# A change to a kernel

A Trainium2 kernel in raw Bass. Each change is traced through the code before it is run; then its result is given, and at the end why.

## The inputs

From the reference program:

~~~python
kernel_name = 'mk_decoder_preln_d1_seqx_r2_84d666'
~~~

The reference program's inputs, by name, type and shape:

~~~text
x: float32 [16, 100, 512]
ctx_1024: float32 [16, 722, 512]
L0_attn_WQ: float32 [512, 2048]
L0_attn_bQ: float32 [2048]
L0_attn_WK: float32 [512, 512]
L0_attn_bK: float32 [512]
L0_attn_WV: float32 [512, 2048]
L0_attn_bV: float32 [2048]
L0_attn_WO: float32 [512, 512]
L0_attn_bO: float32 [512]
L0_attn_sink_scalars: float32 [64]
L0_attn_v_nulls: float32 [64, 32]
L0_xattn_Wq: float32 [512, 512]
L0_xattn_bq: float32 [512]
L0_xattn_Wk: float32 [512, 512]
L0_xattn_bk: float32 [512]
L0_xattn_Wv: float32 [512, 512]
L0_xattn_bv: float32 [512]
L0_xattn_Wo: float32 [512, 512]
L0_xattn_bo: float32 [512]
L0_ffn_w_freq_real: float32 [512, 512]
L0_ffn_w_freq_imag: float32 [512, 512]
L0_ffn_bias: float32 [512]
~~~

## The kernel

This version passes the check below. Parts that the changes do not touch are left out, as marked.

~~~python
from contextlib import ExitStack
import numpy as np
import concourse.bass as bass
import concourse.mybir as mybir
F32 = mybir.dt.float32
F32R = mybir.dt.float32r
ALU = mybir.AluOpType
ACT = mybir.ActivationFunctionType
AX = mybir.AxisListType
B, T, D, KV = 16, 100, 512, 722
DH, NH, NBR = 32, 16, 4
CC = D // 128
BRANCHES = [(16, 0), (128, 16), (128, 0), (256, 144)]
LIVE = [br for br, (high, low) in enumerate(BRANCHES) if low < T]
NL = len(LIVE)
assert LIVE == list(range(NL)) and NL == NBR - 1
# ... lines 17 to 19 left out
RMS_EPS = float(np.finfo(np.float32).eps)
# ... lines 21 to 26 left out
    def count(self, per, k):
        n = self.const * per + k
        return n if self.reg is None else self.reg * (self.factor * per) + n
def need(eng, sem, value):
    if not isinstance(value, int) or value > 0:
        eng.wait_ge(sem, value)
def settle(eng):
    eng.nop(nofuse=True)
class Order:
    def __init__(self, eng, sem):
        self.eng, self.sem, self.n = eng, sem, 0
    def mark(self, ins):
        ins.then_inc(self.sem, 1)
        self.n += 1
        return self.n
# ... lines 42 to 52 left out
def row_stats(dve, order, x, stats, mv, done):
    order.after(order.mark(dve.bn_stats(stats, x)))
    order.after(order.mark(dve.bn_aggr(mv, stats)))
    dve.tensor_scalar(mv[:, 1:2], mv[:, 1:2], LN_EPS, None, ALU.add).then_inc(done, 1)
FOLDS = ("pp", "mp", "pm", "mm")
EVEN, BETWEEN, ODD = slice(0, D // 2 + 1), slice(1, D // 2), slice(D // 2 + 1, D)
class Early:
    def __init__(self, nc, A, ctx):
        self.signs_in, self.w_in = (ctx.enter_context(nc.semaphore(n)) for n in ("early_signs_in", "early_w_in"))
        self.fold_in = [ctx.enter_context(nc.semaphore(f"early_fold_in{c}")) for c in range(CC)]
        with ExitStack() as below:
            sb = lambda n, s: below.enter_context(nc.sbuf_tensor("early_" + n, s, F32))
# ... lines 65 to 68 left out
    def load(self, sp):
        A = self.A
        sp.dma_start(self.signs[:, :, :, :], A["fold_signs"]).then_inc(self.signs_in, 16)
        for c in range(CC):
            rows = slice(128 * c, 128 * c + 128)
# ... lines 74 to 79 left out
def self_program(nc, A, early, x1_dram, y3_dram):
    NQ = NL * D
# ... lines 82 to 85 left out
    HK = 4
    CAP = HK * NL
    RING = NH * NL * T // D
    SV = 2
    with ExitStack() as ctx:
        sb = lambda n, s, d=F32: ctx.enter_context(nc.sbuf_tensor("sa_" + n, s, d))
        ps = lambda n, s: ctx.enter_context(nc.psum_tensor("sa_" + n, s, F32))
        sem = lambda n: ctx.enter_context(nc.semaphore("sa_" + n))
        heads = lambda t, n: t.rearrange("p (h d) -> p h d", h=n)
        WqkH, WqkL = sb("WqkH", [128, CC, NQK], F32R), sb("WqkL", [128, CC, NQK], F32R)
        WvH, WvL = sb("WvH", [128, CC, SV * D], F32R), sb("WvL", [128, CC, SV * D], F32R)
        Wv, WO = sb("Wv", [128, CC, (NBR - SV) * D]), sb("WO", [128, CC, D])
        ident = sb("ident", [128, 128])
        cos, sin = sb("cos", [T, DH // 2]), sb("sin", [T, DH // 2])
        bias_qk, bias_o = sb("bias_qk", [T, NQK]), sb("bias_o", [T, D])
        bv3, vn3, es3, k3, r3, cb = (sb(n, [128, CC]) for n in ("bv3", "vn3", "es3", "k3", "r3", "cb"))
        bvl = sb("bvl", [128, NL, CC])
        xin, xn = sb("xin", [T, D]), sb("xn", [T, D])
        xres_all, x1_all = sb("xres", [T + 1, D]), sb("x1", [T + 1, D])
        xres, x1 = xres_all[0:T, :], x1_all[0:T, :]
        stats, mv, rstd = sb("stats", [T, 6]), sb("mv", [T, 2]), sb("rstd", [T, 1])
        xT = sb("xT", [128, CC, T])
        xTh, xTl = sb("xTh", [128, CC, T], F32R), sb("xTl", [128, CC, T], F32R)
        xsum, out3 = sb("xsum", [128, CC, B]), sb("out3", [128, CC, B])
        qk, rq, ss = sb("qk", [T, NQK]), sb("rq", [T, NQK]), sb("ss", [T, HEADS])
        minus_half, step = sb("minus_half", [T, HEADS]), sb("step", [1, 1])
        tmp = sb("tmp", [T, HEADS * DH // 2])
# ... lines 113 to 120 stand in the diff
        x_in, xres_in, x1_out = sem("x_in"), sem("xres_in"), sem("x1_out")
        setup_in = sem("setup_in")
        ident_in, bias_in, bulk_in = sem("ident_in"), sem("bias_in"), sem("bulk_in")
        dve_order, pool_order = sem("dve_order"), sem("pool_order")
        staged = [sem(f"staged{r}") for r in range(RING)]
        hi_made, lo_made = sem("hi_made"), sem("lo_made")
        sink_steps, null_weights, null_values = sem("sink_steps"), sem("null_weights"), sem("null_values")
        xn_ready, y3_ready, y3_mm, y3_out = (sem(n) for n in ("xn_ready", "y3_ready", "y3_mm", "y3_out"))
        var_ready, rstd_ready, ss_ready, norm_ready = (sem(n) for n in ("var_ready", "rstd_ready", "ss_ready", "norm_ready"))
        xT_mm, xT_hi, xT_copy, xT_lo, sum_ready = (sem(n) for n in ("xT_mm", "xT_hi", "xT_copy", "xT_lo", "sum_ready"))
        v3_mm, out3_ready = sem("v3_mm"), sem("out3_ready")
        qk_mm, qk_ready, sq_ready, roped = sem("qk_mm"), sem("qk_ready"), sem("sq_ready"), sem("roped")
# ... lines 133 to 141 stand in the diff
        QKU = len(UNITS)
        UNITS += [(A["WV"], piece(n), WvH, WvL, c, piece(n)) for n in range(SV) for c in range(CC)]
        stage = [E[:, :, :, :].rearrange("p h n q -> p (h n q)")[:, piece(u)] for u in range(RING)]
        null = slice(96, T + 1)
        NULLS = T + 1 - 96
        row = rb[null, :, :].rearrange("p n q -> p (n q)")
        null_bias = [xres_all[null, :], x1_all[null, :], row[:, 0:D]]
        sinks0, tanh0, exp0 = (row[:, D + 64 * n:D + 64 * n + NH * NL] for n in range(3))
        BIAS = [
            (bias_qk[:, 0:NQ], A["bQ"][0:1, 0:NQ].broadcast_to((T, NQ))),
            (bias_qk[:, NQ:NQK], A["bK"][0:1, :].broadcast_to((T, D))),
            (cos[:, :], A["cos"]), (sin[:, :], A["sin"]),
        ]
        SETUP = [
            (bv3[:, :], A["bV_cols"][:, NL * CC:]),
            (vn3[:, :], A["v_nulls_cols"][:, NL * CC:]),
            (es3[:, :], A["sinks_cols"][:, NL * CC:]),
            (sinks0, A["sinks"][0:1, 0:NL * NH].broadcast_to((NULLS, NL * NH))),
            (V[null, :, :].rearrange("p n d -> p (n d)"), A["v_nulls"][0:1, 0:NQ].broadcast_to((NULLS, NQ))),
        ]
        SETUP += [(t, A["bV"][0:1, D * n:D * n + D].broadcast_to((NULLS, D))) for n, t in enumerate(null_bias)]
        SETUP += [(bvl[:, n, :], A["bV_cols"][:, CC * n:CC * n + CC]) for n in range(NL)]
        BULK = [(Wv[:, c, :], A["WV"][128 * c:128 * c + 128, SV * D:]) for c in range(CC)]
# ... lines 165 to 176 stand in the diff
            body(At(0), cur=True, prev=False, nxt=True, far=True)
            body(At(1), cur=True, prev=True, nxt=True, far=True)
            for n in range(2, B - 2):
                body(At(n), cur=True, prev=True, nxt=True, far=True)
            body(At(B - 2), cur=True, prev=True, nxt=True, far=False)
            body(At(B - 1), cur=True, prev=True, nxt=False, far=False)
            body(At(B), cur=False, prev=True, nxt=False, far=False)
        def batch_of(dram, b, n):
            i = b.const + n if b.reg is None else b.reg + (b.const + n)
            return dram[bass.ds(i, 1)].rearrange("o t d -> (o t) d")
        @block.sync
        def _(sp):
            sp.dma_start(xin[:, :], A["x"][0]).then_inc(x_in, 16)
            sp.dma_start(ident[:, :], A["ident"]).then_inc(ident_in, 16)
            for u, (w, cols, _, _, c, _) in enumerate(UNITS):
                if u >= RING:
                    sp.wait_ge(hi_made, u - RING + 1)
                    sp.wait_ge(lo_made, u - RING + 1)
                sp.dma_start(stage[u % RING], w[128 * c:128 * c + 128, cols]).then_inc(staged[u % RING], 16)
            def body(b, cur, prev, nxt, far):
                if far:
                    need(sp, xn_ready, b.count(1, 2))
# ... lines 199 to 202 left out
                if prev:
                    if b.const == 1:
                        sp.wait_ge(null_values, NL)
                    need(sp, x1_ready, b.count(1, -1))
# ... lines 207 to 210 left out
                    sp.wait_ge(x1_ready, b.count(1, 0))
# ... lines 212 to 218 left out
        def _(pool):
            order = Order(pool, pool_order)
            order.mark(pool.memset(minus_half[:, :], -0.5))
# ... lines 222 to 225 left out
            def nulls():
                pool.wait_ge(setup_in, 16 * len(SETUP))
                pool.drain()
                for n in range(NL):
                    need(pool, null_values, n)
                    pool.tensor_tensor(V[null, n, :], V[null, n, :], null_bias[n], ALU.subtract).then_inc(null_values, 1)
                pool.wait_ge(null_values, NL)
            def body(b, cur, prev, nxt, far):
                bn = b.next()
                def mask(g):
                    pool.wait_ge(e_ready, b.count(NH, 4 * g + 4))
                    order.mark(pool.tensor_tensor(step[:, :], minus_half[0:1, 0:1], minus_half[0:1, 0:1], ALU.mult))
                    for br in LIVE:
                        high, low = BRANCHES[br]
                        part = E[0:T, 4 * g:4 * g + 4, br, :]
                        windows = [(-low, 1)] + ([(high - 1, -1)] if high < T else [])
                        for base, sign in windows:
# ... lines 243 to 248 left out
                            else:
                                order.mark(ins)
# ... lines 251 to 278 left out
        def _(act):
            def highs(units):
                for u in units:
                    _, _, high, _, c, to = UNITS[u]
                    act.wait_ge(staged[u % RING], 16 * (u // RING + 1))
                    act.activation(high[:, c, to], stage[u % RING], ACT.Copy).then_inc(hi_made, 1)
            def null_exps():
                act.wait_ge(setup_in, 16 * len(SETUP))
                act.activation(tanh0, sinks0, ACT.Tanh).then_inc(sink_steps, 1)
                act.activation(r3[:, :], es3[:, :], ACT.Tanh).then_inc(sink_steps, 1)
                act.wait_ge(sink_steps, 2)
                act.activation(exp0, tanh0, ACT.Exp).then_inc(sink_steps, 1)
                act.activation(es3[:, :], r3[:, :], ACT.Exp).then_inc(sink_steps, 1)
                act.wait_ge(sink_steps, 4)
                act.wait_ge(lo_made, len(UNITS))
                for br in range(NL):
                    w = exp0[:, NH * br:NH * br + NH].unsqueeze(2).broadcast_to((NULLS, NH, T))
                    act.activation(E[null, :, br, :], w, ACT.Copy).then_inc(null_weights, 1)
            def body(b, cur, prev, nxt, far):
                bn = b.next()
                def value(br):
# ... lines 300 to 316 stand in the diff
                    if cur and g == 1:
                        value(2)
                    if cur:
                        act.wait_ge(hT_mm, b.count(QC // 4, g + 1))
                        act.activation(qkTh[:, 4 * g:4 * g + 4, :], heads(pp[:, hT_bank(g), 0:4 * T], 4),
                                       ACT.Copy).then_inc(hT_hi, 1)
                    if nxt and g == 1:
                        act.wait_ge(xT_mm, bn.count(1, 1))
                        act.activation(xTh[:, :, :], heads(pt[:, 0:CC * T], CC), ACT.Copy).then_inc(xT_hi, 1)
                if nxt and not cur:
                    highs(range(2, 3 * CC))
                for g in range(QB + 1):
                    if nxt and not cur and 0 < g < QB:
                        highs(range((g + 1) * CC + CC, (g + 2) * CC + CC))
                    if cur and g < NH // 4:
                        for h in range(4 * g, 4 * g + 4):
                            act.wait_ge(s_mm, b.count(NH, h + 1))
                            act.activation(E[0:T, h, :, :], heads(pq[0:T, h % 4, 0:NL * T], NL), ACT.Exp).then_inc(e_ready, 1)
                    if nxt and g:
                        n = g - 1
                        if n == 0:
                            need(act, hT_mm, bn.count(QC // 4, 0))
                        act.wait_ge(qk_ready, bn.count(QB, g))
                        act.activation(rq[:, D * n:D * n + D], qk[:, D * n:D * n + D], ACT.Square).then_inc(sq_ready, 1)
                if nxt and not cur:
                    null_exps()
            each_batch(act, body)
        @block.vector
        def _(dve):
            order = Order(dve, dve_order)
            then = lambda ins: order.after(order.mark(ins))
            def lows(units):
                for u in units:
                    _, _, high, low, c, to = UNITS[u]
# ... lines 351 to 361 stand in the diff
                then(dve.tensor_tensor(cb[:, :], cb[:, :], bvl[:, 2, :], ALU.add))
                then(dve.tensor_scalar(cb[:, :], cb[:, :], 1.0 / NBR, None, ALU.mult))
                dve.wait_ge(sink_steps, 4)
                then(dve.tensor_tensor(k3[:, :], es3[:, :], vn3[:, :], ALU.mult))
                then(dve.scalar_tensor_tensor(k3[:, :], bv3[:, :], float(T), k3[:, :], ALU.mult, ALU.add))
                then(dve.tensor_scalar(r3[:, :], es3[:, :], float(T), float(NBR), ALU.add, ALU.mult))
                then(dve.reciprocal(r3[:, :], r3[:, :]))
            half = DH // 2
            seg = lambda t, n: heads(t[:, D * n:D * n + D], NH)
            cos3, sin3 = (t[:, :].unsqueeze(1).broadcast_to((T, NH, half)) for t in (cos, sin))
            ta, tb = (heads(tmp[:, NH * half * n:NH * half * (n + 1)], NH) for n in range(2))
            def body(b, cur, prev, nxt, far):
                bn = b.next()
                def rope(n):
                    q, r = seg(qk, n), seg(rq, n)
                    even, odd = q[:, :, 0:DH:2], q[:, :, 1:DH:2]
                    first, second = r[:, :, 0:half], r[:, :, half:DH]
                    dve.wait_ge(norm_ready, bn.count(QB, n + 1))
                    then(dve.tensor_tensor(q, q, ss[:, NH * n:NH * n + NH].unsqueeze(2).broadcast_to((T, NH, DH)), ALU.mult))
                    order.mark(dve.tensor_tensor(ta, odd, sin3, ALU.mult))
                    whole = order.mark(dve.tensor_tensor(first, even, cos3, ALU.mult))
                    order.mark(dve.tensor_tensor(tb, odd, cos3, ALU.mult))
                    turned = order.mark(dve.tensor_tensor(second, even, sin3, ALU.mult))
                    order.after(whole)
                    order.mark(dve.tensor_tensor(first, first, ta, ALU.subtract))
# ... lines 387 to 392 left out
                def normalised(n):
                    need(dve, xT_mm, n)
# ... lines 395 to 405 left out
                def squares(n):
# ... lines 407 to 409 left out
                    if n < NL:
                        then(ins)
                        ins = dve.tensor_scalar(part, part, 1.0 / DH, RMS_EPS, ALU.mult, ALU.add)
                    ins.then_inc(ss_ready, 1)
                def turned():
                    dve.wait_ge(xT_hi, bn.count(1, 1))
                    dve.tensor_copy(xT[:, :, :], heads(pt[:, 0:CC * T], CC)).then_inc(xT_copy, 1)
                    dve.wait_ge(xT_copy, bn.count(1, 1))
                    dve.tensor_tensor(xTl[:, :, :], xT[:, :, :], xTh[:, :, :].bitcast(F32), ALU.subtract).then_inc(xT_lo, 1)
                def summed():
                    at = bn.const if bn.reg is None else bn.reg + bn.const
                    dve.tensor_reduce(xsum[:, :, bass.ds(at, 1)], xT[:, :, :], AX.X, ALU.add).then_inc(sum_ready, 1)
                if nxt and not cur:
# ... lines 423 to 427 left out
                    lows(range(2, CC))
                    lows(range(CC, 2 * CC))
                    dve.wait_ge(bias_in, 16 * len(BIAS))
                    biased(0)
                    lows(range(2 * CC, 3 * CC))
                    squares(0)
                    biased(1)
                    lows(range(3 * CC, 4 * CC))
                    squares(1)
                    biased(2)
                    lows(range(QKU, QKU + 2))
                    squares(2)
                    biased(3)
                    lows(range(QKU + 2, QKU + CC))
                    squares(3)
                    rope(0)
                    lows(range(QKU + CC, len(UNITS)))
                    rope(1)
                    statistics(1)
                    summed()
# ... lines 448 to 462 stand in the diff
                if prev:
                    dve.wait_ge(num_used, b.count(NL, 2 - NL))
                    order.mark(dve.tensor_tensor(rb[:, 0, :], rb[:, 0, :], rb[:, 1, :], ALU.add))
                    dve.wait_ge(num_used, b.count(NL, 0))
                    order.after(order.n)
                    dve.tensor_tensor(rb[:, 0, :], rb[:, 0, :], rb[:, 2, :], ALU.add).then_inc(ctx_ready, 1)
                if cur:
                    low(2)
                    low(3)
                if nxt:
                    turned()
                if prev:
                    need(dve, x1_out, b.count(16, -16))
                    dve.wait_ge(xres_in, b.count(16, 0))
                    dve.wait_ge(y_mm, b.count(1, 0))
                    dve.tensor_tensor(x1[:, :], pw[0:T, :], xres[:, :], ALU.add).then_inc(x1_ready, 1)
                if not (cur or nxt or far):
                    dve.wait_ge(y3_mm, 1)
                    dve.tensor_tensor(xn[0:B, :], pp[0:B, 0, :], bias_o[0:B, :], ALU.add).then_inc(y3_ready, 1)
                if nxt:
                    summed()
                    biased(0)
                    biased(1)
                    squares(0)
                    biased(2)
                    squares(1)
                    biased(3)
                    squares(2)
                    squares(3)
                    rope(0)
                if far:
                    statistics(b.const + 2)
                if nxt:
                    rope(1)
                if cur and not nxt:
                    each = lambda t: t[:, :].unsqueeze(2).broadcast_to((128, CC, B))
                    dve.wait_ge(v3_mm, 1)
                    then(dve.tensor_tensor(out3[:, :, :], pw[:, 0:CC * B].rearrange("p (c b) -> p c b", c=CC),
# ... lines 501 to 509 stand in the diff
                if far:
                    normalised(b.const + 2)
                if cur and not prev:
                    constants()
                order.finish()
            each_batch(dve, body)
        @block.tensor
        def _(pe):
            pe.wait_ge(ident_in, 16)
            def value(br):
                for c in range(CC):
                    if br < SV:
                        last = split3(pe, pp[0:T, v_bank(br), :], xTh[:, c, :], xTl[:, c, :],
                                      WvH[:, c, piece(br)], WvL[:, c, piece(br)], c == 0, c == CC - 1)
                    else:
                        last = pe.matmul(pp[0:T, v_bank(br), :], xT[:, c, :], Wv[:, c, piece(br - SV)],
                                         start=c == 0, stop=c == CC - 1)
                last.then_inc(v_mm, 1)
            def body(b, cur, prev, nxt, far):
                bn = b.next()
                def turn(g):
                    pe.wait_ge(roped, b.count(QB, g + 1))
                    if g == 0:
                        pe.wait_ge(v_ready, b.count(NL, 2))
                    elif g == 2:
                        pe.wait_ge(v_ready, b.count(NL, 3))
                    else:
                        pe.wait_ge(hT_lo, b.count(QC // 4, (g + 1) // 2))
                    for i in range(4):
# ... lines 539 to 557 stand in the diff
                    if not prev:
                        pe.wait_ge(bulk_in, 16 * len(BULK))
                    value(2)
# ... lines 561 to 567 stand in the diff
                if cur:
# ... lines 569 to 575 stand in the diff
                    last.then_inc(y_mm, 1)
                if not (cur or nxt or far):
                    pe.wait_ge(out3_ready, 1)
                    pe.wait_ge(v_ready, NL * B)
                    for c in range(CC):
                        last = pe.matmul(pp[0:B, 0, :], out3[:, c, :], WO[:, c, :], start=c == 0, stop=c == CC - 1)
                    last.then_inc(y3_mm, 1)
                if cur:
                    pe.wait_ge(hT_lo, b.count(QC // 4, QC // 4))
                for n in range(QB):
                    if cur:
                        for h in range(4 * n, 4 * n + 4):
                            if h < 4:
                                need(pe, num_used, b.count(NL, 0))
                            else:
                                pe.wait_ge(e_ready, b.count(NH, h - 3))
                            rows, g = slice(DH * (h % 4), DH * (h % 4) + DH), h // 4
                            q = lambda t: t[rows, g:NL * 4:4, :]
                            k = lambda t: t[rows, NL * 4 + g, :]
                            split3(pe, heads(pq[0:T, h % 4, 0:NL * T], NL), k(qkTh), k(qkTl), q(qkTh), q(qkTl),
                                   True, True).then_inc(s_mm, 1)
                    if nxt:
# ... lines 598 to 603 left out
                        cols = slice(D * n, D * n + D)
                        for c in range(CC):
                            last = split3(pe, pp[0:T, qk_bank(n), :], xTh[:, c, :], xTl[:, c, :],
                                          WqkH[:, c, cols], WqkL[:, c, cols], c == 0, c == CC - 1)
                        last.then_inc(qk_mm, 1)
                if cur and not nxt:
                    pe.wait_ge(sum_ready, B)
                    pe.wait_ge(x1_ready, b.count(1, 0))
                    for o in range(CC):
                        for c in range(CC):
                            at = NQ - SV * D + 128 * o
                            last = pe.matmul(pw[:, B * o:B * o + B], Wv[:, c, at:at + 128], xsum[:, c, :],
                                             start=c == 0, stop=c == CC - 1)
                    last.then_inc(v3_mm, 1)
                if nxt:
                    for br in range(SV):
                        if not cur:
                            pe.wait_ge(lo_made, QKU + CC * br + CC)
                        pe.wait_ge(qk_ready, bn.count(QB, QB - 1 + br))
                        value(br)
                if cur:
                    pe.wait_ge(v_ready, b.count(NL, NL))
                    pe.wait_ge(masked, b.count(1, 1))
# ... lines 627 to 649 stand in the diff
    def __init__(self, i):
        self.i = i
        self.rest = i == 12
        self.g, self.t = divmod(i, 3)
        self.rows = 4 * self.REST if self.rest else 128
        self.dims = 128 if self.rest else 2 * DH
    def blocks(self):
        if self.rest:
            return [(DH * g, slice(self.REST * g, self.REST * (g + 1)), 3 * DH, g, slice(T - self.REST, T))
                    for g in range(4)]
        out = []
        for n in range(2):
            h = self.t + n
            lo, hi = max(128 * self.t, T * h), min(128 * self.t + 128, T * h + T)
            out.append((DH * n, slice(lo - 128 * self.t, hi - 128 * self.t), DH * h, self.g, slice(lo - T * h, hi - T * h)))
        return out
def cross_program(nc, A, early, x1_dram, y3_dram, out_dram):
    NT = 13
    STEPS = [[Tile(i) for i in range(NT)][2 * s:2 * s + 2] for s in range(7)]
    TILES = [t for s in STEPS for t in s]
# ... lines 670 to 675 left out
    SLICES = [(half, kind, n) for half in range(2) for kind, n in
              [("K", g) for g in range(4)] + [("V", 3 * half + k) for k in range(3)]]
# ... lines 678 to 683 left out
    with ExitStack() as ctx:
        sb = lambda n, s, d=F32: ctx.enter_context(nc.sbuf_tensor("ca_" + n, s, d))
        ps = lambda n, s: ctx.enter_context(nc.psum_tensor("ca_" + n, s, F32))
        sem = lambda n: ctx.enter_context(nc.semaphore("ca_" + n))
        chunks = lambda t, n: t.rearrange("p (c d) -> p c d", c=n)
        KH, K32, KL, V = [None, None], [None, None], [None, None], [None, None]
        def own(p):
            KH[p] = sb(f"KH{p}", [128, CC, KV], F32R)
            with ExitStack() as below:
                K32[p] = below.enter_context(nc.sbuf_tensor(f"ca_K32{p}", [128, CC, KV], F32))
            KL[p] = sb(f"KL{p}", [128, CC, KV], F32R)
            V[p] = sb(f"V{p}", [128, KC, D])
# ... lines 696 to 698 left out
        S = [sb(f"S{r}", [128, KV]) for r in range(SLOTS)]
# ... lines 700 to 702 left out
        folded, spread = early.fold["pp"], early.fold["mp"]
        WkH, WkL, WvH, WvL = (sb(n, [128, CC, D], F32R) for n in ("WkH", "WkL", "WvH", "WvL"))
        WqT, WoT = sb("WqT", [128, CC, D]), sb("WoT", [128, CC, D])
        ident = sb("ident", [128, 128])
# ... lines 707 to 715 left out
        REST = Tile.REST
# ... lines 717 to 731 left out
        NUM, DEN = 0, 2 * T
# ... lines 733 to 756 left out
        y_mm, x2_ready, x2f_ready, f_mm, out_ready = (
            sem(n) for n in ("y_mm", "x2_ready", "x2f_ready", "f_mm", "out_ready"))
        SETUP = [(ident[:, :], A["ident"]), (tail_keys[:, :], A["tail_keys"]),
# ... lines 760 to 762 left out
                 (bias_o[:, :], A["xbo"][0:1, :].broadcast_to((T, D))),
                 (bias_f[:, :], A["ffn_bias"][0:1, :].broadcast_to((T, D)))]
# ... lines 765 to 827 left out
        def _(sp):
            def load_context(b, half):
                k0, kn = HALVES[half]
                i = b.const + 1 if b.reg is None else b.reg * b.factor + (b.const + 1)
                for piece in range(2):
                    need(sp, ctx_hi, b.next().count(4, 2 * half + piece - 1))
                    need(sp, ctx_lo, b.next().count(4, 2 * half + piece - 1))
                    src = A["ctxT"][bass.ds(i, 1), 256 * piece:256 * piece + 256, k0:k0 + kn]
                    sp.dma_start(raw[:, piece, :, 0:kn], src.rearrange("o (c p) k -> p (o c) k", p=128)).then_inc(ctx_in[piece], 16)
            def rest_queries(b):
                sp.wait_ge(zeroed, 4)
                need(sp, s_mm, b.count(NT, 0))
# ... lines 840 to 852 left out
            def body(b, par, tiles, prev, nxt):
# ... lines 854 to 858 left out
                if nxt:
                    need(sp, x1T_mm, b.count(1, 1))
# ... lines 861 to 879 left out
        def _(pool):
            for i in range(B):
                pool.dma_start(x1_dram[i], y3_dram[i:i + 1, :].broadcast_to((T, D)),
# ... lines 883 to 886 left out
            order.mark(pool.memset(minus_half[:, :], -0.5))
            order.mark(pool.memset(minus_one[:, :], -1.0))
# ... lines 889 to 896 left out
            def context_low(bn, piece):
                kn, cs = HALVES[piece // 2][1], slice(2 * (piece % 2), 2 * (piece % 2) + 2)
# ... lines 899 to 903 left out
            def shifts(tb, tp, t):
                r, rows = ring(t, tp), slice(0, t.rows)
# ... lines 906 to 908 left out
            def weights(tb, tp, t):
                r, rows = ring(t, tp), slice(0, t.rows)
# ... lines 911 to 914 left out
            def inverse(tb, tp, t):
                r, k, rows = ring(t, tp), slot(tb, t), slice(0, t.rows)
                ob, oi = slot_before(tb, t)
                need(pool, o_mm, parts_done(ob, Tile(oi)))
# ... lines 919 to 922 left out
            def scales(done):
                order.after(order.mark(pool.tensor_scalar(rstd[:, :], squares[:, :], 1.0 / D, LN_EPS, ALU.mult, ALU.add)))
                order.after(order.mark(pool.tensor_tensor(rstd[:, :], rstd[:, :], minus_half[:, :], ALU.pow)))
                pool.tensor_tensor(center[:, :], away[:, :], rstd[:, :], ALU.mult).then_inc(done, 1)
            def place_output(tb, tp, t):
# ... lines 928 to 930 left out
                if n == 0:
                    need(pool, y_mm, tb.count(1, 0))
                pool.wait_ge(o_kept, tb.count(GROUPS, n + 1))
                pool.tensor_tensor(ctxT[:, n, :], NR[:, 0, :], NR[:, 1, :], ALU.mult).then_inc(ot_ready, 1)
            def query_low(bn):
                pool.drain()
                for h in range(4):
                    rows, cols = slice(DH * h, DH * h + DH), slice(T * h, T * h + T)
                    pool.wait_ge(q_hi, bn.count(4, h + 1))
                    need(pool, q_lo, bn.count(4, h))
# ... lines 941 to 989 left out
        def _(pe):
# ... lines 991 to 997 left out
            for c in range(CC):
                pe.wait_ge(spread_ready, c + 1)
                for k in range(CC):
                    last = pe.matmul(acc[:, k, :], early.dft[:, c, 128 * k:128 * k + 128], spread[:, c, :],
# ... lines 1002 to 1007 left out
            def project(bn, pn, n):
# ... lines 1009 to 1012 left out
                need(pe, kv_out, bn.count(NSL, n - 1))
                cH, cL = context_of(bn, half)
                for c in range(CC):
                    if kind == "K":
                        cols = slice(128 * k, 128 * k + 128)
                        last = split3(pe, pF[:, n % 2, 0:kn], WkH[:, c, cols], WkL[:, c, cols],
                                      cH[:, c, 0:kn], cL[:, c, 0:kn], c == 0, c == CC - 1)
                    else:
                        keys = slice(KEY0[k] - k0, KEY0[k] - k0 + 128)
# ... lines 1022 to 1024 left out
            def transposed(x, done):
                for c in range(CC):
                    last = pe.transpose(pX[:, T * c:T * c + T], x[:, 128 * c:128 * c + 128], ident[0:T, 0:T])
                last.then_inc(done, 1)
            def score(tb, tp, t):
# ... lines 1030 to 1036 left out
                need(pe, s_ready, tb.count(NT, t.i))
                parts = [(slice(0, 512 - SPLIT), slice(SPLIT, 512)), (slice(512 - SPLIT, KV), slice(512, KV + SPLIT))]
                for keys, cols in parts:
# ... lines 1040 to 1042 left out
                    else:
                        rows = slice(128 * t.t, 128 * t.t + 128)
# ... lines 1045 to 1047 left out
            def weights_T(tb, tp, t):
                pe.wait_ge(p_ready, tb.count(NT, t.i + 1))
                need(pe, pt_ready, tb.count(NT, t.i))
                for k in range(KC):
                    last = pe.transpose(pT[:, 128 * k:128 * k + t.rows],
                                        S[slot(tb, t)][0:t.rows, KEY0[k]:KEY0[k] + 128], ident[0:t.rows, 0:t.rows])
                last.then_inc(pt_mm, 1)
            def rest_values(tb, tp, t):
# ... lines 1056 to 1059 left out
                pe.matmul(pO[3 * DH:128, DEN:DEN + n], rZ[0:n, r:r + 1].broadcast_to((n, DH)), ident[0:n, 0:n],
                          start=True, stop=True)
                for g in range(4):
                    at = NUM + REST * g
                    for k in range(KC):
                        last = pe.matmul(pO[3 * DH:128, at:at + REST], V[tp][:, k, 128 * g + 3 * DH:128 * g + 128],
                                         PT[t.i % 2][:, k, REST * g:REST * g + REST], start=k == 0, stop=k == KC - 1)
                last.then_inc(o_mm, 1)
            def strip_order(sizes):
                at, order = {}, []
                for n, (strip, columns) in enumerate(sizes):
                    for k in range(KC):
                        order.append((at.get(strip, 0), n, k))
                        at[strip] = at.get(strip, 0) + columns
                return [(n, k) for _, n, k in sorted(order)]
            def values(one, two):
# ... lines 1076 to 1081 left out
                need(pe, o_kept, tb.count(GROUPS, sum(x.t == 2 for x in TILES[:t.i])))
# ... lines 1083 to 1085 left out
                for tb, tp, t, (_, cols, to, g, q) in blocks:
                    r, at = slot(tb, t), T * (g % 2)
                    pe.matmul(pO[to:to + DH, DEN + at + q.start:DEN + at + q.stop],
                              rZ[:, r:r + 1].broadcast_to((128, DH)), ident[:, cols], start=True, stop=True)
                for n, k in strip_order([(x[2], x[4].stop - x[4].start) for _, _, _, x in blocks]):
                    tb, tp, t, (_, cols, to, g, q) = blocks[n]
                    at = T * (g % 2)
                    last = pe.matmul(pO[to:to + DH, NUM + at + q.start:NUM + at + q.stop],
                                     V[tp][:, k, 128 * g + to:128 * g + to + DH], PT[t.i % 2][:, k, cols],
# ... lines 1095 to 1097 left out
            def body(b, par, tiles, prev, nxt):
                bn = b.next()
                for s in range(7):
# ... lines 1101 to 1107 left out
                    if s == 5 and prev:
# ... lines 1109 to 1112 left out
                        pe.matmul(pX[0:T, :], ident[0:T, 0:T], x2[:, :], start=False, stop=True).then_inc(f_mm, 1)
# ... lines 1114 to 1126 left out
                    if s == 2 and tiles and not prev:
                        pe.wait_ge(q_ready, bn.count(CC, CC))
                        for c in range(CC):
                            ins = pe.matmul(pX[0:T, :], bv[:, c:c + 1].broadcast_to((128, T)), WoT[:, c, :],
                                            start=c == 0, stop=c == CC - 1)
                        ins.then_inc(bias_mm, 1)
                    if s == 2 and prev:
# ... lines 1134 to 1139 left out
                        pe.matmul(pX[0:T, :], ident[0:T, 0:T], x2[:, :], start=False, stop=True).then_inc(y_mm, 1)
# ... lines 1141 to 1156 left out
        def _(act):
            act.wait_ge(early.w_in, 16 * len(WSPLIT))
            for u, (wh, _, c) in enumerate(WSPLIT):
                act.activation(wh[:, c, :], early.staged[u][:, :], ACT.Copy).then_inc(w_hi, 1)
            for c in range(CC):
                act.wait_ge(spread_mm, c + 1)
                act.activation(spread[:, c, :], acc[:, CC + c, :], ACT.Copy).then_inc(spread_ready, 1)
# ... lines 1164 to 1166 left out
            def context_high(bn, piece):
                kn, cs = HALVES[piece // 2][1], slice(2 * (piece % 2), 2 * (piece % 2) + 2)
# ... lines 1169 to 1172 left out
                act.activation(high[:, cs, 0:kn], raw[:, piece % 2, :, 0:kn], ACT.Copy).then_inc(ctx_hi, 1)
            def keep(bn, pn, n):
                half, kind, k = slice_of(bn, n)
                act.wait_ge(kv_mm, bn.count(NSL, n + 1))
                if kind == "V":
                    scale = tail_keys[:, 0:1] if k == KC - 1 else 1.0
                    act.activation(V[pn][:, k, :], pF[:, n % 2, :], ACT.Copy, scale=scale).then_inc(kv_out, 1)
# ... lines 1180 to 1184 left out
                act.activation(KH[pn][:, k, k0:k0 + kn], whole, ACT.Copy).then_inc(k_hi, 1)
            def exps_left(tb, tp, t):
                r, rows = ring(t, tp), slice(0, t.rows)
# ... lines 1188 to 1192 left out
                need(act, rz_ready, ob.count(NT, oi + 1))
                act.activation(top[r][rows, :], top[r][rows, :], ACT.Exp, bias=shift[rows, r:r + 1],
                               scale=SCALE, accum_out=Z[rows, r:r + 1]).then_inc(z_ready, 1)
            def exps(tb, tp, t):
                r, rows = ring(t, tp), slice(0, t.rows)
# ... lines 1198 to 1201 left out
            def keep_scores(tb, tp, t):
                ob, oi = slot_before(tb, t)
                need(act, pt_mm, ob.count(NT, oi + 1))
                act.wait_ge(s_mm, tb.count(NT, t.i + 1))
                act.activation(S[slot(tb, t)][0:t.rows, :], scores[0:t.rows, :], ACT.Copy).then_inc(s_ready, 1)
            def keep_weights_T(tb, tp, t):
                need(act, o_mm, tb.count(PARTS, 2 * (t.i - t.i % 2)))
                act.wait_ge(pt_mm, tb.count(NT, t.i + 1))
                act.activation(PT[t.i % 2][:, :, 0:t.rows], chunks(pT[:, 0:KC * 128], KC)[:, :, 0:t.rows],
                               ACT.Copy).then_inc(pt_ready, 1)
            def keep_output(tb, tp, t):
# ... lines 1213 to 1215 left out
                need(act, ot_ready, tb.count(GROUPS, n))
# ... lines 1217 to 1221 left out
                act.activation(out, src, ACT.Copy).then_inc(o_kept, 1)
            def first_total(bn):
                act.wait_ge(x_in, bn.count(16, 16))
                need(act, xn2_ready, bn.count(1, -2))
                need(act, out_ready, bn.count(1, -2))
                act.activation(pX[0:T, :], xin[:, :], ACT.Copy, accum_out=total[:, 0:1]).then_inc(total1_ready, 1)
# ... lines 1228 to 1234 left out
            def body(b, par, tiles, prev, nxt):
                bn, pn = b.next(), 1 - par
                for s in range(7):
# ... lines 1238 to 1247 left out
                    if s == (5 if tiles else 2) and nxt:
                        need(act, s_mm, b.count(NT, NT - 1 if tiles else 0))
                        act.wait_ge(q_ready, bn.count(CC, CC))
                        for h in range(4):
                            rows = slice(DH * h, DH * h + DH)
                            act.activation(QH[rows, :, T * h:T * h + T], qT[rows, :, :], ACT.Copy).then_inc(q_hi, 1)
# ... lines 1254 to 1265 left out
                    if s == 1 and nxt:
                        act.wait_ge(x1T_mm, bn.count(1, 1))
                        act.activation(xT[:, :, :], chunks(pX[:, 0:CC * T], CC), ACT.Copy).then_inc(x1T_ready, 1)
# ... lines 1269 to 1287 left out
                    if s == 0 and not tiles and nxt:
                        for c in range(CC):
                            act.wait_ge(M_mm, c + 1)
                            act.activation(M[:, c, :], acc[:, c, :], ACT.Copy, scale=1.0 / D).then_inc(M_ready, 1)
                    for x in slices(s, 1, b, par, tiles, nxt):
                        keep(*x)
                    if s == 2 and prev:
                        act.wait_ge(y_mm, b.count(1, 0))
                        act.activation(x2[:, :], pX[0:T, :], ACT.Copy, accum_out=total[:, 0:1]).then_inc(x2_ready, 1)
                    if s == 1 and tiles:
                        act.wait_ge(rq_in, b.count(64, 64))
                        act.activation(RH[:, :], R32[:, :], ACT.Copy).then_inc(r_hi, 1)
# ... lines 1300 to 1304 left out
                    if s == 4 and prev:
                        act.wait_ge(x2T_mm, b.count(1, 1))
                        act.activation(xT[:, :, :], chunks(pX[:, 0:CC * T], CC), ACT.Copy).then_inc(x2T_ready, 1)
# ... lines 1308 to 1313 left out
                    if s == 6 and prev:
                        act.wait_ge(f_mm, b.count(1, 0))
                        act.activation(x2[:, :], pX[0:T, :], ACT.Copy).then_inc(out_ready, 1)
# ... lines 1317 to 1320 left out
        def _(dve):
# ... lines 1322 to 1324 left out
            for c in range(CC):
                dve.wait_ge(early.fold_in[c], 16 * (len(FOLDS) + 1))
                done = {0: order.mark(dve.tensor_scalar(folded[:, c, EVEN], folded[:, c, EVEN], signs[:, c, 0, 0:1],
                                                        None, ALU.mult))}
                for f in (1, 2, 3):
                    for kind in range(2):
# ... lines 1331 to 1333 left out
                        ins = dve.scalar_tensor_tensor(
                            folded[:, c, cols], fold[FOLDS[f]][:, c, cols], signs[:, c, f, kind:kind + 1],
                            folded[:, c, cols], ALU.mult, ALU.add)
                        done[kind] = order.mark(ins)
# ... lines 1338 to 1345 left out
            def first_context_low(bn, piece):
                kn, cs = HALVES[piece // 2][1], slice(2 * (piece % 2), 2 * (piece % 2) + 2)
# ... lines 1348 to 1351 left out
            def first_query_low():
                dve.wait_ge(zeroed, 4)
                for h in range(4):
                    rows, cols = slice(DH * h, DH * h + DH), slice(T * h, T * h + T)
# ... lines 1356 to 1358 left out
            def body(b, par, tiles, prev, nxt):
                bn, pb = b.next(), b.next(-1)
                for s in range(7):
# ... lines 1362 to 1366 left out
                    for tb, tp, t in cur:
                        r, rows = ring(t, tp), slice(0, t.rows)
                        ob, oi = before(tb, t, RING)
                        need(dve, z_ready, ob.count(NT, oi + 1))
                        dve.wait_ge(s_ready, tb.count(NT, t.i + 1))
                        dve.max(top[r][rows, 0:8], S[slot(tb, t)][rows, :]).then_inc(peaked, 1)
                    for k in range(TOPK // 8):
                        for tb, tp, t in cur:
                            r, rows = ring(t, tp), slice(0, t.rows)
                            if k:
# ... lines 1377 to 1380 left out
                                n_of[t.i] = order.mark(dve.max(top[r][rows, 8 * k:8 * k + 8], W[r][rows, :]))
                        for tb, tp, t in cur:
                            r, rows = ring(t, tp), slice(0, t.rows)
                            eight = top[r][rows, 8 * k:8 * k + 8]
                            if k == 0:
                                ob, oi = before(tb, t, RING)
                                need(dve, p_ready, ob.count(NT, oi + 1))
# ... lines 1388 to 1394 left out
                            else:
                                n_of[t.i] = order.mark(ins)
# ... lines 1397 to 1420 left out
def kernel(**inputs):
# ... lines 1422 to 1443 left out
    arrays = {
        "cos": f32(np.cos(rope)), "sin": f32(np.sin(rope)), "ident": np.eye(128, dtype=np.float32),
# ... lines 1446 to 1467 left out
~~~

## The check

Each version is built for the chip and then run in the instruction-level simulator with its race detector on. The run must end, and the outputs must be finite and agree with the reference within bounds. A version can fail by a data race, a semaphore race, a deadlock, NaN or inf, wrong values, a read of memory that it has not written, or a refusal by the build. The simulator fills memory that was never written with NaN and refuses most reads of bytes that still belong to an earlier tile.

## Change 1, to the kernel above

~~~diff
--- before.py
+++ after.py
@@ -113,8 +113,8 @@
         qkTh, qkTl = sb("qkTh", [128, QC, T], F32R), sb("qkTl", [128, QC, T], F32R)
         E = sb("E", [128, NH, NL, T])
         V = sb("V", [T + 1, NL, D])
-        pick = sb("pick", [T + 1, 64 + DH])
-        rden, rb = sb("rden", [128, T]), sb("rb", [128, NL, CC * T])
+        fours = sb("fours", [T + 1, DH])
+        rb = sb("rb", [128, NL, CC * T])
         ctxT = rb[:, 0, :].rearrange("p (c q) -> p c q", c=CC)
         pp, pq = ps("pp", [128, 2, 512]), ps("pq", [128, 4, 512])
         pt, pw = ps("pt", [128, 512]), ps("pw", [128, 512])
@@ -133,9 +133,9 @@
         v_mm, v_ready = sem("v_mm"), sem("v_ready")
         hT_mm, hT_hi, hT_lo = sem("hT_mm"), sem("hT_hi"), sem("hT_lo")
         s_mm, e_ready, masked = sem("s_mm"), sem("e_ready"), sem("masked")
-        den_mm, rden_ready, rb_mm, rb_ready = sem("den_mm"), sem("rden_ready"), sem("rb_mm"), sem("rb_ready")
+        den_mm, den_ready = sem("den_mm"), sem("den_ready")
         num_mm, num_used, ctx_ready = sem("num_mm"), sem("num_used"), sem("ctx_ready")
-        pick_ready, y_mm, x1_ready = sem("pick_ready"), sem("y_mm"), sem("x1_ready")
+        fours_ready, y_mm, x1_ready = sem("fours_ready"), sem("y_mm"), sem("x1_ready")
         piece = lambda n: slice(D * n, D * n + D)
         UNITS = [(A["WQ"] if n < NL else A["WK"], piece(n if n < NL else 0), WqkH, WqkL, c, piece(n))
                  for n in range(QB) for c in range(CC)]
@@ -165,12 +165,7 @@
         BULK += [(WO[:, :, :], A["WO"].rearrange("(c p) o -> p c o", p=128)),
                  (bias_o[:, :], A["bO"][0:1, :].broadcast_to((T, D)))]
         v_bank, qk_bank, hT_bank = (lambda br: br % 2), (lambda n: n % 2), (lambda g: (1, 1, 0, 1)[g])
-        def picker(c):
-            return pick[:, 64:64 + DH] if c == 0 else pick[:, DH - 1 - c:2 * DH - 1 - c]
-        def spread(c, k):
-            at = DH * k + c
-            return ident[DH * k:DH * k + DH, at:at + 1].broadcast_to((DH, DH))
-        rb_bank = [pq[:, 3, T:T + CC * T], pt[:, 0:CC * T], pw[:, 0:CC * T]]
+        den_bank = [pq[:, 3, T:T + CC * T], pt[:, 0:CC * T], pw[:, 0:CC * T]]
         block = ctx.enter_context(nc.Block())
         def each_batch(eng, body):
             body(At(-1), cur=False, prev=False, nxt=True, far=True)
@@ -300,17 +295,12 @@
                     act.wait_ge(v_mm, b.count(NL, br + 1))
                     act.activation(V[0:T, br, :], pp[0:T, v_bank(br), :], ACT.Copy).then_inc(v_ready, 1)
                 if cur:
-                    need(act, num_mm, b.count(HK, 0))
+                    need(act, num_mm, b.count(NL * HK, 0))
                     if not prev:
                         act.wait_ge(null_values, NL)
                         act.wait_ge(null_weights, NL)
                     value(0)
                     value(1)
-                if prev:
-                    need(act, y_mm, b.count(1, -1))
-                    for n in range(NL):
-                        act.wait_ge(rb_mm, b.count(HK * NL, HK * (n + 1 - NL)))
-                        act.activation(rb[:, n, :], rb_bank[n], ACT.Copy).then_inc(rb_ready, 1)
                 if nxt and not cur:
                     highs(range(2))
                 for g in range(QC // 4):
@@ -351,11 +341,6 @@
                     dve.wait_ge(hi_made, u + 1)
                     dve.tensor_tensor(low[:, c, to], stage[u % RING], high[:, c, to].bitcast(F32),
                                       ALU.subtract).then_inc(lo_made, 1)
-            def picks():
-                then(dve.memset(pick[:, 0:64 + CAP], 0.0))
-                order.mark(dve.memset(pick[:, DH - 1:DH], float(NBR)))
-                order.mark(dve.memset(pick[:, 64:65], float(NBR)))
-                dve.memset(pick[:, 64 + CAP:64 + DH], float(NBR)).then_inc(pick_ready, 1)
             def constants():
                 dve.wait_ge(setup_in, 16 * len(SETUP))
                 then(dve.tensor_tensor(cb[:, :], bvl[:, 0, :], bvl[:, 1, :], ALU.add))
@@ -448,15 +433,18 @@
                     rope(2)
                     rope(3)
                     normalised(1)
-                    picks()
+                    dve.memset(fours[:, :], float(NBR)).then_inc(fours_ready, 1)
                     order.finish()
                     return
                 if cur:
                     low(0)
                 if prev:
-                    dve.wait_ge(num_mm, b.count(HK, 0))
+                    need(dve, y_mm, b.count(1, -1))
                     for n in range(NL):
-                        dve.wait_ge(rb_ready, b.count(NL, n + 1 - NL))
+                        dve.wait_ge(den_mm, b.count(NL * HK, HK * (n + 1 - NL)))
+                        dve.reciprocal(rb[:, n, :], den_bank[n]).then_inc(den_ready, 1)
+                        dve.wait_ge(num_mm, b.count(NL * HK, HK * (n + 1 - NL)))
+                        dve.wait_ge(den_ready, b.count(NL, n + 1 - NL))
                         dve.tensor_tensor(rb[:, n, :], pq[:, n, 0:CC * T], rb[:, n, :], ALU.mult).then_inc(num_used, 1)
                 if cur:
                     low(1)
@@ -501,9 +489,6 @@
                                            each(k3), ALU.add))
                     then(dve.tensor_tensor(out3[:, :, :], out3[:, :, :], each(r3), ALU.mult))
                     dve.tensor_tensor(out3[:, :, :], out3[:, :, :], each(cb), ALU.add).then_inc(out3_ready, 1)
-                if cur:
-                    dve.wait_ge(den_mm, b.count(HK, HK))
-                    dve.reciprocal(rden[:, :], pq[:, 3, 0:T]).then_inc(rden_ready, 1)
                 if nxt:
                     rope(2)
                     rope(3)
@@ -539,19 +524,6 @@
                         last = pe.transpose(pp[:, hT_bank(g), T * i:T * i + T],
                                             rq[:, 128 * (4 * g + i):128 * (4 * g + i) + 128], ident[0:T, 0:T])
                     last.then_inc(hT_mm, 1)
-                if prev:
-                    pe.wait_ge(rden_ready, b.count(1, 0))
-                    if not cur:
-                        pe.wait_ge(out3_ready, 1)
-                    settle(pe)
-                    for n in range(NL):
-                        for g in range(CC):
-                            for k in range(HK):
-                                rows = slice(DH * k, DH * k + DH)
-                                last = pe.matmul(rb_bank[n][rows, T * g:T * g + T], spread(NL * g + n, k),
-                                                 rden[rows, :], start=True, stop=True)
-                                if g == CC - 1:
-                                    last.then_inc(rb_mm, 1)
                 if cur:
                     turn(0)
                     pe.wait_ge(v_ready, b.count(NL, 1))
@@ -561,7 +533,7 @@
                     turn(1)
                 if nxt:
                     pe.wait_ge(xn_ready, bn.count(1, 1))
-                    need(pe, rb_ready, b.count(NL, 0))
+                    need(pe, den_ready, b.count(NL, 0))
                     for c in range(CC):
                         last = pe.transpose(pt[:, T * c:T * c + T], xn[:, 128 * c:128 * c + 128], ident[0:T, 0:T])
                     last.then_inc(xT_mm, 1)
@@ -569,7 +541,7 @@
                     turn(2)
                     turn(3)
                 if prev:
-                    pe.wait_ge(rb_ready, b.count(NL, 0))
+                    pe.wait_ge(den_ready, b.count(NL, 0))
                     pe.wait_ge(ctx_ready, b.count(1, 0))
                     for c in range(CC):
                         last = pe.matmul(pw[0:T, :], ctxT[:, c, :], WO[:, c, :], start=c == 0, stop=c == CC - 1)
@@ -627,23 +599,22 @@
                     if not prev:
                         pe.wait_ge(null_values, NL)
                         pe.wait_ge(null_weights, NL)
-                        pe.wait_ge(pick_ready, 1)
-                    for c in range(CAP):
-                        g, n = divmod(c, NL)
-                        for k in range(HK):
-                            last = pe.matmul(pq[DH * k:DH * k + DH, 3, 0:T], picker(c), E[0:T + 1, HK * g + k, n, :],
-                                             start=c == 0, stop=c == CAP - 1)
-                            if c == CAP - 1:
-                                last.then_inc(den_mm, 1)
-                    for c in range(CAP):
-                        g, n = divmod(c, NL)
-                        for k in range(HK):
-                            h = HK * g + k
-                            last = pe.matmul(pq[DH * k:DH * k + DH, n, T * g:T * g + T],
-                                             V[0:T + 1, n, DH * h:DH * h + DH], E[0:T + 1, h, n, :],
-                                             start=True, stop=True)
-                            if c == CAP - 1:
-                                last.then_inc(num_mm, 1)
+                        pe.wait_ge(fours_ready, 1)
+                    for n in range(NL):
+                        for g in range(CC):
+                            for k in range(HK):
+                                last = pe.matmul(den_bank[n][DH * k:DH * k + DH, T * g:T * g + T], fours[:, :],
+                                                 E[0:T + 1, HK * g + k, n, :], start=True, stop=True)
+                                if g == CC - 1:
+                                    last.then_inc(den_mm, 1)
+                        for g in range(CC):
+                            for k in range(HK):
+                                h = HK * g + k
+                                last = pe.matmul(pq[DH * k:DH * k + DH, n, T * g:T * g + T],
+                                                 V[0:T + 1, n, DH * h:DH * h + DH], E[0:T + 1, h, n, :],
+                                                 start=True, stop=True)
+                                if g == CC - 1:
+                                    last.then_inc(num_mm, 1)
             each_batch(pe, body)
 class Tile:
     REST = 4 * T - 3 * 128
~~~

### Trace

1. The hunks in order.
- Buffers: `pick` and `rden` are removed. `fours` is new, shape [T+1, DH] = [101, 32]. `rb` stays.
- Semaphores: `rden_ready`, `rb_mm`, `rb_ready` and `pick_ready` are removed. `den_ready` and `fours_ready` are new.
- `picker` and `spread` are removed. `rb_bank` becomes `den_bank`: n=0 is `pq` bank 3 columns 100..499, n=1 is `pt` columns 0..399, n=2 is `pw` columns 0..399.
- ACT: the threshold on `num_mm` scales by NL*HK = 12. The copies of PSUM into `rb` are removed.
- DVE: `picks()` becomes a memset of `fours`. The prev section gains reciprocals of `den_bank[n]` into `rb`. The old reciprocal into `rden` is removed.
- PE: the spread block is removed with its waits `rden_ready`, `out3_ready` (when not cur) and `settle`. Waits on `rb_ready` become `den_ready`. The end of a cur body writes the denominators straight into `den_bank`, interleaved with the numerators.

2. Operand legality. `fours[:, :]` is a stationary operand of 101 rows by 32 columns, and `E[0:T + 1, h, n, :]` is 101 by 100. The output starts at partition 32k and runs for 100 columns. Bank 3 ends at column 500 of 512, so each output fits one bank. `dve.reciprocal(rb[:, n, :], den_bank[n])` has one PSUM fp32 input and an SBUF output. The following product reads `pq` and `rb`, so only one input is in PSUM. All are legal. Space shrinks.

3. Values. `fours` holds NBR = 4, so each denominator output is 4 times the sum over 101 keys, repeated on the 32 rows of head 4g+k. The numerator for head 4g+k is in rows 32k.. and columns 100g.., the same place. The quotient agrees with the old pick, reciprocal and spread. Every matmul has `start=True` and none accumulates, so clearing a bank's bits costs nothing.

4. Counts. Per batch, `den_mm` and `num_mm` each rise by 4 for each n, 12 in total. In body At(1) the DVE waits `b.count(12, 4*(n-2))` = 4, 8, 12. In At(2) it is 16, 20, 24, and in At(16) 184, 188, 192. Sixteen batches give 192. `den_ready` rises 3 per batch, and the DVE waits 1, 2, 3 at At(1). PE waits 3 there, which is 48 at At(16). ACT waits `num_mm` at 12 before it overwrites V for batch 1. These agree.

5. Could the new order hang? In At(1), DVE runs `low(0)` and then the reciprocals. Those need `den_mm` and `num_mm` from At(0), already issued by PE, and `y_mm` at 0. PE issues `turn(0)` and `turn(1)` before it waits `den_ready`. DVE needs nothing between that depends on a PE instruction behind that wait. No cycle is visible.

6. `rb` is shared with setup data in `row`, partitions 96..100: `sinks0`, `tanh0`, `exp0` and a null bias. DVE first writes it at At(1), after `den_mm` 4. PE waited `null_values` and `null_weights` at NL before those matmuls, so Pool and ACT had finished with the rows. Later, `need(dve, y_mm, b.count(1, -1))` protects `ctxT` against the previous output matmul. Same-engine reads of the reciprocal wait on `den_ready`. `fours` is covered by `fours_ready`.

7. `den_bank[0]` in bank 3. Before the writes, PE waits `masked`, which follows Pool's wait on `e_ready` of all heads, so ACT has read the scores. In the next body head 3 writes bank 3 again. `need(pe, num_used, b.count(NL, 0))` comes first, and `num_used` follows the reciprocal. Numerators use banks 0, 1 and 2, each read only after its own `num_mm` group. This region is ordered.

8. `den_bank[1]` in `pt`. This bank is now written at the end of body b, while in the same body `pt` held the transposed xn. Its readers are ACT's copy to `xTh` and the DVE's copy in `turned()`. DVE waits `xT_hi` and its own `xT_copy` before `biased`, and PE waits `qk_ready` at `bn.count(QB, QB - 1 + br)` before `value(br)`. So both reads end before the denominators. In At(15) there is no xn, and the earlier denominators were read before PE passed `den_ready`. Closed for every body.

9. `den_bank[2]` in `pw`, middle trips. PE writes y into `pw`, and DVE reads it with `dve.tensor_tensor(x1[:, :], pw[0:T, :], xres[:, :], ALU.add)`. That instruction precedes the `biased` calls on the DVE queue, which the Trainium skill's PSUM page calls strict FIFO. PE's wait for all of `qk_ready` therefore stands behind it. In At(15), which has no nxt, PE waits `x1_ready` at `b.count(1, 0)` explicitly.

10. The last cur body has another user of `pw`. Under `if cur and not nxt` PE writes `pw[:, B * o:B * o + B]` for o = 0..3, columns 0..63, ending in `v3_mm`. DVE waits `v3_mm` and reads `pw[:, 0:CC * B]` into `out3`. Which line keeps PE off `pw` until that read ends? Previously, `pw` was next written in At(16), behind `pe.wait_ge(out3_ready, 1)` in the spread block, and that wait is gone with the block. The surviving `out3_ready` wait is also in At(16), before `y3_mm`.

11. PE's path in At(15) after `v3_mm`: the nxt block is skipped. Then come `v_ready` at `b.count(NL, NL)` = 48 and `masked`. `v_ready` comes from ACT's value copies. `masked` comes from Pool, which hangs on ACT's exponentials and PE's scores. None of them waits for the DVE `out3` read. Then n=0 and n=1 run without any wait, and n=2 writes `pw[32k..32k+31, 0:100]` with g = 0. DVE's read covers all 128 partitions, columns 0..63. These are the same bytes and bank, and nothing orders them.

12. Could a hidden line order them? The stretch from `v3_mm` to the denominators is printed, either in the body or as diff context. The DVE read itself is printed with its `v3_mm` wait. DVE may happen to be quick, as 8 groups of matmuls lie between, but duration is no ordering. The PSUM page asks for a semaphore guard by bank and quadrant.

13. Weighing. Values, counts, space, legality and banks `pq` and `pt` hold. The one fault is in batch 15: PE's denominators for n=2 overwrite `pw` with no wait on DVE's read of the v3 product. The missing order exists on every schedule, so the race detector should report it; wrong output would need a late DVE. The forecast is a data race on `pw`.

Verdict before the run: it fails with a data race (chance of passing: 5 in 100).

### Result

The version failed with a data race.

~~~text
PsumBankConflict: PSUM bank conflict (core 0): PE WRITE(sa_pw) and the earlier DVE READ(sa_pw) both use PSUM bank 7, partitions 0-31, and nothing orders them: the earlier instruction is DVE instruction #968 and engine PE is only synchronized with DVE instructions through #967.
Prior Instruction I-4039 : DVE TensorTensor wait:S[sa_v3_mm]>=1 out=[dt.float32@sa_out3_set:[[64, 128], [1, 64]]] in=[dt.float32@sa_pw_set:[[512, 128], [1, 64]], dt.float32@sa_k3_set:[[4, 128], [1, 4], [0, 16]]] op=AluOpType.add  update:S[sa_dve_order]++1
Current Instruction I-8558 :  PE Matmult out=[dt.float32@sa_pw_set:[[512, 32], [1, 100]]] in=[dt.float32@sa_E_set+200:[[4800, 101], [1, 100]], dt.float32@sa_fours_set:[[32, 101], [1, 32]]] start_tensor_calc=True stop_tensor_calc=True tile_size=(128, 32) tile_position=(0, 0) 
~~~

## Trying a fix

Steps 10 and 11 found it: DVE #968, the `out3` read behind `sa_v3_mm`, meets PE's I-8558 into `sa_pw`, partitions 0-31; PE knows DVE only through #967. PE needs `out3_ready` before the denominators, in the one cur body without nxt.

~~~diff
--- before.py
+++ after.py
@@ -601,4 +601,6 @@
                         pe.wait_ge(null_weights, NL)
                         pe.wait_ge(fours_ready, 1)
+                    if not nxt:
+                        pe.wait_ge(out3_ready, 1)
                     for n in range(NL):
                         for g in range(CC):
~~~

`out3_ready` rises after the chained `out3` instructions, so the read of `pw` is finished when PE passes. DVE needs only `v3_mm` and earlier PE work to get there, so no cycle arises. The later wait for the same count in At(16) still holds, and no space is added. The risk left is a second conflict hidden behind this one; `pq`, `pt` and the middle trips of `pw` trace as ordered. Chance of passing: 88 in 100.

The patched version passed the check.

The patched version passed, so the reported pair is ordered and no hang or later fault appeared in the simulator; it was not run on a chip. The patch cures the fault and keeps the whole change. In At(15) it gives up the overlap of the n=0 and n=1 matmuls with the `out3` instructions. Only n=2 writes `pw`, so the wait could stand in the loop before n=2, which no run tested.

## Why change 1 failed

The rule comes from the message and from the Trainium skill's PSUM page, which asks for a semaphore guard by bank and quadrant. Before the change, the next write of `pw` after the v3 product was the spread block of the following body, behind `pe.wait_ge(out3_ready, 1)`.

On a chip, overlap would raise `PSUM_COLLISION` and spoil the read. The 64 matmuls of n=0 and n=1 lie between, so a run may escape: not run.

The trace in hindsight. The forecast was right, by the real cause. Steps 10 and 11 decided it. Step 12 is false in "8 groups of matmuls lie between": n=0 and n=1 each run 16 denominator and 16 numerator matmuls, so 64 in all, which is four groups of 16 or sixteen groups of 4. The finding does not rest on it. Steps 7 and 11 describe `masked`, whose increment stands in left-out Pool lines; the message settles that it brings no order with the `out3` read. The hang question of step 5 is settled only for the patched version, which passed. Step 9's middle trips are ordered through `qk_ready` and DVE queue order, and the patched version passed with no further wait there.

To carry over. When a change removes a block and moves a PSUM write earlier, list the waits that stood before the old write, and check in each peeled body, the last one above all, that every earlier reader of that bank and quadrant is still ordered before the new write, by a wait on that read or on something ordered after it.
